# A change to a kernel

A Trainium2 kernel in Tile for eight cores. Each change is traced through the code before it is run; then its result is given, and at the end why.

## The inputs

From the reference program:

~~~python
kernel_name = 'mk_xattn_ffn_d1_seqx_r8_baec4b'
~~~

The reference program's inputs, by name, type and shape, before any split over the cores:

~~~text
x: bfloat16 [4, 256, 128]
ctx_1024: bfloat16 [4, 1601, 128]
L0_xattn_Wq: bfloat16 [128, 128]
L0_xattn_bq: bfloat16 [128]
L0_xattn_Wk: bfloat16 [128, 128]
L0_xattn_bk: bfloat16 [128]
L0_xattn_Wv: bfloat16 [128, 128]
L0_xattn_bv: bfloat16 [128]
L0_xattn_Wo: bfloat16 [128, 128]
L0_xattn_bo: bfloat16 [128]
L0_ffn_Wr: bfloat16 [8, 128]
L0_ffn_W1: bfloat16 [8, 128, 512]
L0_ffn_b1: bfloat16 [8, 512]
L0_ffn_Wo: bfloat16 [512, 128]
L0_ffn_bo: bfloat16 [128]
L0_ffn_gamma: bfloat16 [128]
L0_ffn_beta: bfloat16 [128]
~~~

## The kernel

This version passes the check below.

~~~python
from contextlib import ExitStack
from concourse import mybir
from concourse.masks import make_identity
A = mybir.AluOpType
AF = mybir.ActivationFunctionType
X = mybir.AxisListType.X
BF = mybir.dt.bfloat16
F32 = mybir.dt.float32
U32 = mybir.dt.uint32
NK = 1601
NC = 13
NKP = NC * 128
H = 16
TGT = 801.0
NCOUNT = 6
GROUPS = [(0, 6), (6, 6), (12, 4)]
STAGGER = 2.0
ON_ACT = [[0, 0, 1, 2, 2, 2], [1, 2, 2, 2, 1, 1], [1, 2, 1, 1, 1, 0]]
ON_PE = [[2, 3, 3, 3, 3, 3], [3, 3, 3, 2, 1, 0], [2, 1, 1, 0, 0, 0]]
def input_shard_spec():
    return {
        "x": (("core_a", "core_b"), "hbm", None),
        "ctx_1024": (("core_a", "core_b"), None, None),
    }
def kernel(tc, ins, outs):
    nc = tc.nc
    with (
        ExitStack() as ES,
        tc.sbuf_pool(name="cst", bufs=1) as C,
        tc.sbuf_pool(name="work", bufs=1) as W,
        tc.sbuf_pool(name="rot", bufs=3) as R,
    ):
        zer = C.tile([128, 512], BF, name="zer")
        nc.vector.memset(zer[:], 0.0)
        ctx = C.tile([128, NC, 128], BF, name="ctx")
        nc.vector.memset(ctx[:, 12, :], 0.0)
        cin = ins["ctx_1024"][0]
        nc.sync.dma_start(out=ctx[:, 0:12, :], in_=cin[0:1536, :].rearrange("(p c) d -> p c d", c=12))
        xt = C.tile([128, 128], BF, name="xt")
        nc.scalar.dma_start(out=xt[:], in_=ins["x"][0])
        wraw = C.tile([128, 4, 128], BF, name="wraw")
        wnames = ["L0_xattn_Wk", "L0_xattn_Wq", "L0_xattn_Wv", "L0_xattn_Wo"]
        nc.sync.dma_start(out=wraw[:, 0, :], in_=ins[wnames[0]][:, :])
        nc.sync.dma_start(out=ctx[0:65, 12, :], in_=cin[1536:1601, :])
        nc.scalar.dma_start(out=wraw[:, 1, :], in_=ins[wnames[1]][:, :])
        bq = C.tile([128, 1], BF, name="bq")
        nc.sync.dma_start(out=bq[:], in_=ins["L0_xattn_bq"][:].rearrange("(p o) -> p o", o=1))
        nc.sync.dma_start(out=wraw[:, 2, :], in_=ins[wnames[2]][:, :])
        nc.sync.dma_start(out=wraw[:, 3, :], in_=ins[wnames[3]][:, :])
        wr = C.tile([8, 128], BF, name="wr")
        nc.sync.dma_start(out=wr[:], in_=ins["L0_ffn_Wr"][:, :])
        bcs = C.tile([128, 4, 128], BF, name="bcs")
        for i, n in enumerate(["L0_xattn_bv", "L0_ffn_gamma", "L0_ffn_beta", "L0_xattn_bo"]):
            nc.sync.dma_start(out=bcs[:, i, :], in_=ins[n][:].rearrange("(o d) -> o d", o=1).broadcast_to([128, 128]))
        brow = C.tile([1, 128], BF, name="brow")
        nc.sync.dma_start(out=brow[:], in_=ins["L0_ffn_bo"][:].rearrange("(o d) -> o d", o=1))
        b1 = C.tile([8, 512], BF, name="b1")
        nc.sync.dma_start(out=b1[:], in_=ins["L0_ffn_b1"][:, :])
        w1 = C.tile([128, 8, 512], BF, name="w1")
        nc.sync.dma_start(out=w1[:], in_=ins["L0_ffn_W1"].rearrange("e d i -> d e i"))
        wo2 = C.tile([128, 4, 128], BF, name="wo2")
        nc.sync.dma_start(out=wo2[:], in_=ins["L0_ffn_Wo"].rearrange("(c p) d -> p c d", p=128))
        idb = C.tile([128, 128], BF, name="idb")
        make_identity(nc, idb[:])
        hmf = C.tile([128, 16], F32, name="hmf")
        nc.gpsimd.memset(hmf[:], 1.0)
        nc.gpsimd.affine_select(out=hmf[:], in_=hmf[:], compare_op=A.is_ge, fill=0.0, base=0,
                                pattern=[[-8, 16]], channel_multiplier=1)
        nc.gpsimd.affine_select(out=hmf[:], in_=hmf[:], compare_op=A.is_ge, fill=0.0, base=7,
                                pattern=[[8, 16]], channel_multiplier=-1)
        mhalf = C.tile([128, 1], F32, name="mhalf")
        nc.vector.memset(mhalf[:], -0.5)
        mone = C.tile([128, 1], F32, name="mone")
        nc.vector.memset(mone[:], -1.0)
        ones = C.tile([128, 128], BF, name="ones")
        nc.vector.memset(ones[:], 1.0)
        hmb = C.tile([128, 16], BF, name="hmb")
        negi = C.tile([128, 128], BF, name="negi")
        cT = C.tile([128, NKP], BF, name="cT")
        kT = C.tile([128, NKP], BF, name="kT")
        nc.vector.memset(kT[:, NK:NKP], 0.0)
        wT = C.tile([128, 4, 128], BF, name="wT")
        wkT, wqT, wvT, woT = (wT[:, i, :] for i in range(4))
        qT = W.tile([128, 128], BF, name="qT")
        qz = W.tile([128, 16, 128], BF, name="qz")
        kmean = W.tile([128, 1], F32, name="kmean")
        def head_mask(h, eng):
            eng.tensor_scalar(qz[:, h, :], qT[:], hmf[:, h:h + 1], None, op0=A.mult)
        bqf = W.tile([128, 1], F32, name="bqf")
        sums = W.tile([128, 1], F32, name="sums")
        mhl = W.tile([128, 2], BF, name="mhl")
        nkm = W.tile([128, 1], F32, name="nkm")
        xn = W.tile([128, 128], BF, name="xn")
        xnT = W.tile([128, 128], BF, name="xnT")
        ET = mybir.EngineType
        with tc.psum_pool(name="pro", bufs=1) as PP, tc.manual_schedule(engines={ET.PE, ET.DVE, ET.Activation}):
            warm = PP.tile([128, 512], F32, name="warm")
            qps = PP.tile([128, 512], F32, name="qps")
            mps = qps[:, 384:388]
            qpb = qps[:].bitcast(BF)
            wps = warm[:].bitcast(BF)
            cps = [PP.tile([128, 512], BF, name=f"cps{j}") for j in range(3)] + [wps[:, 512:640]]
            def flip(c):
                nc.tensor.transpose(cps[c // 4][:, (c % 4) * 128:(c % 4 + 1) * 128], ctx[:, c, :], idb[:])
            def kproj(lo, hi):
                kps = PP.tile([128, 512], F32, tag="kps", name="kps", bufs=3)
                nc.tensor.matmul(kps[:, 0:hi - lo], wkT, cT[:, lo:hi], start=True, stop=True)
                return kps
            for i in range(7):
                nc.tensor.matmul(warm[:], zer[:, 0:128], zer[:], start=True, stop=True)
            st1 = W.tile([128, 6], F32, name="l1s")
            ag = W.tile([128, 2], F32, name="l1a")
            rs = W.tile([128, 1], F32, name="l1r")
            nc.vector.bn_stats(out=st1[:], in_=xt[:])
            nc.vector.bn_aggr(out=ag[:], in_=st1[:])
            nc.vector.tensor_scalar(rs[:], ag[:, 1:2], 1e-5, None, op0=A.add)
            nc.gpsimd.tensor_tensor(rs[:], rs[:], mhalf[:], op=A.pow)
            nc.gpsimd.tensor_scalar(bqf[:], bq[:], 1.0, None, op0=A.mult)
            for c in range(4):
                flip(c)
            nc.scalar.copy(cT[:, 0:512], cps[0][:])
            nc.tensor.transpose(wps[:, 0:128], wraw[:, 0, :], idb[:])
            nc.vector.tensor_copy(wkT, wps[:, 0:128])
            for c in range(NC):
                nc.tensor.matmul(mps[:, 0:1], ctx[:, c, :], ones[:, 0:1], start=c == 0, stop=c == NC - 1)
            nc.vector.tensor_copy(sums[:], mps[:, 0:1])
            nc.vector.tensor_scalar(mhl[:, 0:1], sums[:], 1.0 / NK, None, op0=A.mult)
            nc.vector.scalar_tensor_tensor(mhl[:, 1:2], sums[:], 1.0 / NK, mhl[:, 0:1], op0=A.mult, op1=A.subtract)
            for c in range(4, 8):
                flip(c)
            nc.vector.tensor_copy(cT[:, 512:1024], cps[1][:])
            nc.tensor.matmul(mps[:, 2:4], wkT, mhl[:], start=True, stop=True)
            for c in range(8, 13):
                flip(c)
            nc.scalar.copy(cT[:, 1024:1536], cps[2][:])
            nc.vector.tensor_reduce(kmean[:], mps[:, 2:4], axis=X, op=A.add)
            nc.vector.tensor_scalar(xn[:], xt[:], ag[:, 0:1], rs[:, 0:1], op0=A.subtract, op1=A.mult)
            nc.vector.tensor_scalar(nkm[:], kmean[:], -1.0, None, op0=A.mult)
            nc.tensor.transpose(qpb[:, 0:128], wraw[:, 1, :], idb[:])
            nc.vector.tensor_copy(wqT, qpb[:, 0:128])
            k0 = kproj(0, 512)
            nc.scalar.activation(kT[:, 0:512], k0[:], AF.Identity, bias=nkm[:, 0:1])
            nc.tensor.transpose(qpb[:, 128:256], xn[:], idb[:])
            nc.vector.tensor_copy(xnT[:], qpb[:, 128:256])
            k1 = kproj(512, 1024)
            nc.vector.tensor_copy(cT[:, 1536:1664], cps[3][:, 0:128])
            nc.tensor.matmul(qps[:, 256:384], wqT, xnT[:], start=True, stop=True)
            nc.vector.tensor_scalar(kT[:, 512:1024], k1[:], kmean[:, 0:1], None, op0=A.subtract)
            nc.vector.tensor_scalar(qT[:], qps[:, 256:384], bqf[:, 0:1], 8.0 ** -0.5, op0=A.add, op1=A.mult)
            k2 = kproj(1024, 1536)
            nc.scalar.activation(kT[:, 1024:1536], k2[:], AF.Identity, bias=nkm[:, 0:1])
            head_mask(0, nc.vector)
            k3 = kproj(1536, NK)
            nc.vector.tensor_scalar(kT[:, 1536:NK], k3[:, 0:NK - 1536], kmean[:, 0:1], None, op0=A.subtract)
            for h in range(1, 5):
                head_mask(h, nc.vector)
            for h in range(5, H):
                head_mask(h, nc.gpsimd)
            nc.vector.tensor_copy(hmb[:], hmf[:])
        PB = ES.enter_context(tc.psum_pool(name="big", bufs=2, reuse_waits="tile"))
        PM = ES.enter_context(tc.psum_pool(name="misc", bufs=3, reuse_waits="tile"))
        PO = ES.enter_context(tc.psum_pool(name="acc", bufs=1, reuse_waits="tile"))
        nc.gpsimd.tensor_scalar(negi[:], idb[:], -1.0e30, None, op0=A.mult)
        y = C.tile([128, H, NKP], BF, name="y")
        nc.gpsimd.memset(y[:, :, NK:NKP], 0.0)
        def scores(h, split):
            for j in range(2):
                lo, hi = (0, 1024) if j == 0 else (1024, NK)
                yps = PB.tile([128, 1024], F32, tag="big", name="yps")
                for a in range(lo, hi, 512):
                    b = min(hi, a + 512)
                    nc.tensor.matmul(yps[:, a - lo:b - lo], qz[:, h, :], kT[:, a:b], start=True, stop=True)
                if split and j == 1:
                    nc.vector.tensor_copy(y[:, h, lo:hi], yps[:, 0:hi - lo])
                else:
                    nc.scalar.copy(y[:, h, lo:hi], yps[:, 0:hi - lo])
        half = C.tile([128, 1], F32, name="half")
        nc.gpsimd.memset(half[:], 0.5)
        kmz = W.tile([128, 16], BF, name="kmz")
        nc.gpsimd.tensor_scalar(kmz[:], hmf[:], kmean[:, 0:1], None, op0=A.mult)
        gram = W.tile([128, 128], BF, name="gram")
        t1 = W.tile([128, 128], BF, name="t1")
        cvb = W.tile([128, 128], BF, name="cvb")
        prod = W.tile([128, 128], BF, name="prod")
        sg = W.tile([128, 16], F32, name="sg")
        mu = W.tile([128, 16], F32, name="mu")
        def spread():
            gps = PM.tile([128, 512], F32, tag="m", name="gps")
            for c in range(NC):
                nc.tensor.matmul(gps[:, 0:128], ctx[:, c, :], ctx[:, c, :], start=c == 0, stop=c == NC - 1)
            nc.vector.tensor_scalar(gram[:], gps[:, 0:128], 1.0 / NK, None, op0=A.mult)
            t1p = PM.tile([128, 512], F32, tag="m", name="t1p")
            nc.tensor.matmul(t1p[:, 0:128], gram[:], wkT, start=True, stop=True)
            yield
            nc.vector.tensor_copy(t1[:], t1p[:, 0:128])
            cvp = PM.tile([128, 512], F32, tag="m", name="cvp")
            nc.tensor.matmul(cvp[:, 0:128], wkT, t1[:], start=True, stop=True)
            yield
            nc.vector.tensor_tensor(cvb[:].rearrange("p (h d) -> p h d", d=8),
                                    cvp[:, 0:128].rearrange("p (h d) -> p h d", d=8),
                                    hmf[:].rearrange("p (h o) -> p h o", o=1).broadcast_to([128, 16, 8]), op=A.mult)
            qcp = PM.tile([128, 512], F32, tag="m", name="qcp")
            nc.tensor.matmul(qcp[:, 0:128], cvb[:], qT[:], start=True, stop=True)
            yield
            nc.vector.tensor_tensor(prod[:], qcp[:, 0:128], qT[:], op=A.mult)
            s2p = PM.tile([128, 512], F32, tag="m", name="s2p")
            nc.tensor.matmul(s2p[:, 0:16], prod[:], hmb[:], start=True, stop=True)
            nc.tensor.matmul(s2p[:, 16:32], qT[:], kmz[:], start=True, stop=True)
            yield
            nc.vector.tensor_copy(mu[:], s2p[:, 16:32])
            yield
            nc.vector.tensor_tensor(sg[:], mu[:], mu[:], op=A.mult)
            yield
            nc.vector.tensor_tensor(sg[:], s2p[:, 0:16], sg[:], op=A.subtract)
            yield
            nc.vector.tensor_scalar(sg[:], sg[:], 1e-30, None, op0=A.max)
            bracket(0)
            bracket(1)
            bracket(2)
            yield
        vx = C.tile([128, NC, 16, 9], BF, name="vx")
        def values():
            wvp = PM.tile([128, 1024], BF, tag="m", name="wvp")
            for i in (2, 3):
                nc.tensor.transpose(wvp[:, (i - 2) * 128:(i - 1) * 128], wraw[:, i, :], idb[:])
            nc.scalar.copy(wT[:, 2:4, :], wvp[:, 0:256].rearrange("p (a b) -> p a b", a=2))
            nc.gpsimd.memset(vx[:, :, :, 8:9], 1.0)
            nc.gpsimd.memset(vx[64:128, 12, :, 8:9], 0.0)
            nc.gpsimd.memset(vx[64:65, 12, :, 8:9], 1.0)
            for j in range(2):
                n = 8 if j == 0 else 5
                vps = PB.tile([128, 1024], F32, tag="big", name="vps")
                for c in range(n):
                    cc = j * 8 + c
                    nc.tensor.matmul(vps[:, c * 128:(c + 1) * 128], cT[:, cc * 128:(cc + 1) * 128], wvT, start=True, stop=True)
                nc.scalar.copy(vx[:, j * 8:j * 8 + n, :, 0:8],
                               vps[:, 0:n * 128].rearrange("p (c h d) -> p c h d", c=n, h=16))
        iota = C.tile([128, 8], F32, name="iota")
        wom = W.tile([128, 8], BF, name="wom")
        lx = W.tile([128, 8], F32, name="lx")
        xf = W.tile([128, 128], F32, name="xf")
        def router_prep():
            for e in range(8):
                nc.gpsimd.memset(iota[:, e:e + 1], float(e))
            idf = C.tile([128, 128], F32, name="idf")
            nc.gpsimd.tensor_scalar(idf[:], idb[:], 1.0, None, op0=A.mult)
            wrm = W.tile([8, 1], F32, name="wrm")
            wrd = W.tile([8, 128], F32, name="wrd")
            nc.scalar.activation(wrd[:], wr[:], AF.Identity, scale=1.0 / 128, accum_out=wrm[:])
            wrc = W.tile([8, 128], F32, name="wrc")
            nc.gpsimd.tensor_scalar(wrc[:], wr[:], wrm[:, 0:1], None, op0=A.subtract)
            wrp = PM.tile([128, 512], F32, tag="m", name="wrp")
            nc.tensor.transpose(wrp[:, 0:8], wrc[:], idf[0:8, 0:8])
            wrT = W.tile([128, 8], F32, name="wrT")
            nc.scalar.copy(wrT[:], wrp[:, 0:8])
            wof = W.tile([128, 128], F32, name="wof")
            nc.gpsimd.tensor_scalar(wof[:], wraw[:, 3, :], 1.0, None, op0=A.mult)
            womp = PM.tile([128, 512], F32, tag="m", name="womp")
            nc.tensor.matmul(womp[:, 0:8], wof[:], wrT[:], start=True, stop=True)
            nc.scalar.copy(wom[:], womp[:, 0:8])
            nc.gpsimd.tensor_tensor(xf[:], xt[:], bcs[:, 3, :], op=A.add)
            xtp = PM.tile([128, 512], F32, tag="m", name="xtp")
            nc.tensor.transpose(xtp[:, 0:128], xf[:], idf[:])
            xbT = W.tile([128, 128], F32, name="xbT")
            nc.scalar.copy(xbT[:], xtp[:, 0:128])
            lxp = PM.tile([128, 512], F32, tag="m", name="lxp")
            nc.tensor.matmul(lxp[:, 0:8], xbT[:], wrT[:], start=True, stop=True)
            nc.scalar.copy(lx[:], lxp[:, 0:8])
        ops_ = PO.tile([128, 512], F32, tag="o", name="ops_")
        nc.tensor.matmul(ops_[:, 0:144], zer[:, 0:128], zer[:, 0:144], start=True, stop=False)
        st = []
        for h0, n in GROUPS:
            br = [W.tile([128, 2, n], F32, name=f"br{h0}_{k}") for k in range(3)]
            lo, hi, te = br
            nc.gpsimd.memset(te[:, 0, :], 0.0)
            nc.gpsimd.memset(lo[:, 1, :], TGT - 0.39894 * NK)
            nc.gpsimd.memset(hi[:, 1, :], TGT + 0.39894 * NK)
            st.append(dict(lo=lo, hi=hi, te=te, d=W.tile([128, 2, n], F32, name=f"d{h0}"),
                           pm=W.tile([128, 2, n], U32, name=f"pm{h0}")))
        def bracket(g):
            h0, n = GROUPS[g]
            nc.gpsimd.tensor_tensor(sg[:, h0:h0 + n], sg[:, h0:h0 + n], half[:].broadcast_to([128, n]), op=A.pow)
            nc.gpsimd.tensor_scalar(st[g]["lo"][:, 0, :], sg[:, h0:h0 + n], -1.0, None, op0=A.mult)
            nc.gpsimd.tensor_scalar(st[g]["hi"][:, 0, :], sg[:, h0:h0 + n], 1.0, None, op0=A.mult)
        def finish(h):
            for j in range(2):
                n = 7 if j == 0 else 6
                fps = PB.tile([128, 1024], F32, tag="big", name="fps")
                for c in range(n):
                    cc = j * 7 + c
                    nc.tensor.matmul(fps[:, c * 128:(c + 1) * 128], kT[:, cc * 128:(cc + 1) * 128],
                                     qz[:, h, :], start=True, stop=False)
                    nc.tensor.matmul(fps[:, c * 128:(c + 1) * 128],
                                     y[:, h, cc * 128:(cc + 1) * 128],
                                     negi[:], start=False, stop=True)
                pt = R.tile([128, 7, 128], BF, name="pt")
                nc.scalar.activation(pt[:, 0:n, :], fps[:, 0:n * 128].rearrange("p (c q) -> p c q", c=n), AF.Exp)
                for c in range(n):
                    cc = j * 7 + c
                    nc.tensor.matmul(ops_[:, h * 9:h * 9 + 9], pt[:, c, :], vx[:, cc, h, :],
                                     start=False, stop=False, skip_group_check=True)
        def count(g, p):
            s_ = st[g]
            lo, hi, te, d, pm = (s_[k] for k in ("lo", "hi", "te", "d", "pm"))
            h0, n = GROUPS[g]
            na, nm = ON_ACT[g][p], ON_PE[g][p]
            v = nc.vector
            sa = R.tile([128, 2], F32, name="sa", bufs=4) if na else None
            acc = PM.tile([128, 512], F32, tag="m", name="acc") if nm else None
            for k in range(na):
                i = n - na + k
                du = R.tile([128, NK], BF, name="adump", bufs=2)
                nc.scalar.activation(du[:], y[:, h0 + i, 0:NK], AF.Sign, scale=-1.0, bias=te[:, 0, i:i + 1],
                                     accum_out=sa[:, k:k + 1])
            def one(i):
                if i < nm:
                    mm = R.tile([128, NK], BF, name="mm", bufs=4)
                    v.tensor_scalar(mm[:], y[:, h0 + i, 0:NK], te[:, 0, i:i + 1], None, op0=A.is_lt)
                    for c in range(26):
                        w = min(64, NK - c * 64)
                        nc.tensor.matmul(acc[:, i * 64:i * 64 + w], idb[:], mm[:, c * 64:c * 64 + w],
                                         start=c == 0, stop=c == 25)
                else:
                    du = R.tile([128, NK], BF, name="dump")
                    v.tensor_scalar(du[:], y[:, h0 + i, 0:NK], te[:, 0, i:i + 1], 0.0, op0=A.is_lt, op1=A.add,
                                    accum_out=te[:, 1, i:i + 1])
            def gather():
                if nm:
                    v.tensor_reduce(te[:, 1, 0:nm], acc[:, 0:64 * nm].rearrange("p (k w) -> p k w", w=64),
                                    axis=X, op=A.add)
                if na:
                    v.tensor_scalar(te[:, 1, n - na:n], sa[:, 0:na], 0.5, 0.5 * NK, op0=A.mult, op1=A.add)
            def compare():
                v.tensor_scalar(pm[:, 0, :], te[:, 1, :], TGT, None, op0=A.is_ge)
                v.tensor_scalar(pm[:, 1, :], te[:, 1, :], TGT, None, op0=A.is_lt)
            pb = [pm[:, k:k + 1, :].broadcast_to([128, 2, n]) for k in range(2)]
            def narrow():
                v.copy_predicated(hi[:], pb[0], te[:])
                v.copy_predicated(lo[:], pb[1], te[:])
            steps = ([gather] if na or nm else []) + [compare, narrow]
            if p == NCOUNT - 1:
                steps += [lambda: v.tensor_tensor(d[:, 0, :], hi[:, 1, :], lo[:, 1, :], op=A.add),
                          lambda: v.tensor_scalar(pm[:, 0, :], d[:, 0, :], 2 * TGT, None, op0=A.is_gt),
                          lambda: v.copy_predicated(hi[:], pb[0], lo[:])]
                s_["te"] = hi
            else:
                def slope():
                    v.reciprocal(d[:, 1, :], d[:, 1, :])
                    v.scalar_tensor_tensor(d[:, 0, :], lo[:, 1, :], TGT, d[:, 0, :], op0=A.subtract, op1=A.mult)
                steps += [lambda: v.tensor_tensor(d[:], hi[:], lo[:], op=A.subtract), slope,
                          lambda: v.tensor_tensor(d[:, 0, :], d[:, 0, :], d[:, 1, :], op=A.mult),
                          lambda: v.tensor_tensor(te[:, 0, :], lo[:, 0, :], d[:, 0, :], op=A.subtract)]
            return [lambda i=i: one(i) for i in range(n - na)], steps
        events = [(p + g * STAGGER, g, p, 0) for g in range(len(GROUPS)) for p in range(NCOUNT)]
        for g, (_, n) in enumerate(GROUPS):
            events += [(NCOUNT - 1 + g * STAGGER + STAGGER * (i + 0.5) / n, g, NCOUNT, i) for i in range(n)]
        events.sort()
        with tc.manual_schedule(engines={ET.DVE}):
            todo = []
            sp = spread()
            todo += [(0, lambda: next(sp))] * 8
            for _, g, p, i in events:
                while p and any(t[0] == g for t in todo):
                    todo.pop(0)[1]()
                if (g, p) == (0, 1):
                    for h in range(GROUPS[1][0], H):
                        scores(h, False)
                if (g, p) == (1, 0):
                    values()
                if (g, p) == (1, 2):
                    router_prep()
                if p < NCOUNT:
                    passes, steps = count(g, p)
                else:
                    h = GROUPS[g][0] + i
                    t = st[g]["te"][:, 0, i:i + 1]
                    def mask():
                        nc.vector.tensor_scalar(y[:, h, 0:NK], y[:, h, 0:NK], t, None, op0=A.is_lt)
                        finish(h)
                    passes, steps = [mask], []
                for k, f in enumerate(passes):
                    if (g, p) == (0, 0):
                        scores(k, True)
                        if todo:
                            todo.pop(0)[1]()
                    f()
                    if todo:
                        todo.pop(0)[1]()
                todo += [(g, x) for x in steps]
            assert not todo
        with tc.manual_schedule(engines={ET.PE, ET.DVE}):
            wide = PB.tile([128, 1024], F32, tag="big", name="wide")
            def spin(n):
                for _ in range(n):
                    nc.tensor.matmul(wide[:, 0:512], zer[:, 0:128], zer[:], start=True, stop=True)
            nc.tensor.matmul(ops_[:, 0:144], zer[:, 0:128], zer[:, 0:144], start=False, stop=True)
            spin(4)
            o3 = ops_[:, 0:144].rearrange("p (h e) -> p h e", e=9)
            rden = W.tile([128, 16, 1], F32, name="rden")
            nc.vector.reciprocal(rden[:], o3[:, :, 8:9])
            on = W.tile([128, 16, 8], F32, name="on")
            nc.vector.tensor_tensor(on[:], o3[:, :, 0:8], rden[:].broadcast_to([128, 16, 8]), op=A.mult)
            ob = W.tile([128, 128], BF, name="ob")
            nc.vector.tensor_tensor(ob[:], on[:].rearrange("p h d -> p (h d)"), bcs[:, 0, :], op=A.add)
            otp = PM.tile([128, 512], F32, tag="m", name="otp")
            otb = otp[:].bitcast(BF)[:, 0:128]
            nc.tensor.transpose(otb, ob[:], idb[:])
            oT = W.tile([128, 128], BF, name="oT")
            nc.vector.tensor_copy(oT[:], otb)
            spin(1)
            lgp = PM.tile([128, 512], F32, tag="m", name="lgp")
            nc.tensor.matmul(lgp[:, 0:8], oT[:], wom[:], start=True, stop=True)
            aps = PM.tile([128, 512], F32, tag="m", name="aps")
            nc.tensor.matmul(aps[:, 0:128], oT[:], woT, start=True, stop=True)
            lg = W.tile([128, 8], F32, name="lg")
            x2 = W.tile([128, 128], F32, name="x2")
            mx = W.tile([128, 8], F32, name="mx")
            ix = W.tile([128, 8], U32, name="ix")
            oh = W.tile([128, 8], F32, name="oh")
            ohb = W.tile([128, 8], BF, name="ohb")
            dg = W.tile([128, 8, 128], BF, name="dg")
            s2 = W.tile([128, 6], F32, name="l2s")
            ag2 = W.tile([128, 2], F32, name="l2a")
            rs2 = W.tile([128, 1], F32, name="l2r")
            hb = W.tile([128, 128], BF, name="hb")
            hf = W.tile([128, 128], F32, name="hf")
            hl = W.tile([128, 128], BF, name="hl")
            nc.vector.tensor_tensor(lg[:], lgp[:, 0:8], lx[:], op=A.add)
            nc.vector.tensor_tensor(x2[:], aps[:, 0:128], xf[:], op=A.add)
            nc.vector.max(out=mx[:], in_=lg[:])
            nc.vector.bn_stats(out=s2[:], in_=x2[:])
            nc.vector.max_index(out=ix[:], in_max=mx[:], in_values=lg[:])
            nc.vector.bn_aggr(out=ag2[:], in_=s2[:])
            nc.vector.tensor_scalar(oh[:], iota[:], ix[:, 0:1], None, op0=A.is_equal)
            nc.vector.tensor_scalar(rs2[:], ag2[:, 1:2], 1e-5, None, op0=A.add)
            nc.gpsimd.tensor_tensor(rs2[:], rs2[:], mhalf[:], op=A.pow)
            nc.vector.tensor_scalar(ohb[:], iota[:], ix[:, 0:1], None, op0=A.is_equal)
            for e in range(4):
                nc.vector.tensor_scalar(dg[:, e, :], idb[:], oh[:, e:e + 1], None, op0=A.mult)
            for e in range(4, 8):
                nc.scalar.activation(dg[:, e, :], idb[:], AF.Copy, scale=oh[:, e:e + 1])
            ips = PM.tile([128, 512], F32, tag="m", name="ips")
            nc.tensor.matmul(ips[:], zer[:, 0:128], zer[:], start=True, stop=False)
            spin(3)
            o8p = PM.tile([128, 512], F32, tag="m", name="o8p")
            o8b = o8p[:].bitcast(BF)[0:8, 0:128]
            nc.tensor.transpose(o8b, ohb[:], idb[:])
            ohT = W.tile([8, 128], BF, name="ohT")
            nc.vector.tensor_copy(ohT[:], o8b)
            nc.vector.tensor_scalar(hb[:], x2[:], ag2[:, 0:1], rs2[:, 0:1], op0=A.subtract, op1=A.mult)
            nc.gpsimd.tensor_scalar(hf[:], x2[:], ag2[:, 0:1], rs2[:, 0:1], op0=A.subtract, op1=A.mult)
            nc.gpsimd.tensor_tensor(hl[:], hf[:], hb[:], op=A.subtract)
            for c in range(4):
                nc.tensor.matmul(ips[:, c * 128:(c + 1) * 128], b1[:, c * 128:(c + 1) * 128], ohT[:], start=False,
                                 stop=False, skip_group_check=True)
            spin(3)
            hm = W.tile([128, 8, 128], BF, name="hm")
            for j in range(2):
                hmp = PM.tile([128, 512], F32, tag="m", name="hmp") if j else PB.tile([128, 1024], F32, tag="big", name="hmp")
                for e in range(4):
                    nc.tensor.matmul(hmp[:, e * 128:(e + 1) * 128], hb[:], dg[:, 4 * j + e, :], start=True, stop=True)
                (nc.scalar.copy if j else nc.vector.tensor_copy)(
                    hm[:, 4 * j:4 * j + 4, :], hmp[:, 0:512].rearrange("p (e q) -> p e q", e=4))
            yps2 = PO.tile([128, 512], F32, tag="o", name="yps2")
            nc.tensor.matmul(yps2[:, 0:128], ones[0:1, :], brow[:], start=True, stop=False)
            nc.tensor.matmul(yps2[:, 0:128], idb[:], hb[:], start=False, stop=False)
            spin(2)
            for e in range(8):
                for c in range(4):
                    nc.tensor.matmul(ips[:, c * 128:(c + 1) * 128], w1[:, e, c * 128:(c + 1) * 128], hm[:, e, :],
                                     start=False, stop=False, skip_group_check=True)
            nc.tensor.matmul(ips[:, 0:8], zer[:, 0:128], zer[:, 0:8], start=False, stop=True)
            nc.tensor.matmul(yps2[:, 0:128], idb[:], hl[:], start=False, stop=False)
            spin(2)
            gl = W.tile([128, 4, 128], BF, name="gl")
            for j in range(2):
                nc.scalar.activation(gl[:, 2 * j:2 * j + 2, :],
                                     ips[:, j * 256:(j + 1) * 256].rearrange("p (c q) -> p c q", c=2), AF.Gelu)
            for c in range(4):
                nc.tensor.matmul(yps2[:, 0:128], gl[:, c, :], wo2[:, c, :], start=False, stop=c == 3)
            xb = W.tile([128, 128], F32, name="xb")
            nc.gpsimd.tensor_tensor(xb[:], x2[:], bcs[:, 2, :], op=A.add)
            s3 = W.tile([128, 6], F32, name="l3s")
            ag3 = W.tile([128, 2], F32, name="l3a")
            rs3 = W.tile([128, 1], F32, name="l3r")
            nc.vector.bn_stats(out=s3[:], in_=yps2[:, 0:128])
            nc.vector.bn_aggr(out=ag3[:], in_=s3[:])
            nc.vector.tensor_scalar(rs3[:], ag3[:, 1:2], 1e-12, None, op0=A.add)
            nc.gpsimd.tensor_tensor(rs3[:], rs3[:], mhalf[:], op=A.pow)
            z = W.tile([128, 128], F32, name="z")
            nc.vector.scalar_tensor_tensor(z[:], yps2[:, 0:128], ag3[:, 0:1], bcs[:, 1, :], op0=A.subtract, op1=A.mult)
            mine = W.tile([128, 128], BF, name="mine")
            nc.vector.scalar_tensor_tensor(mine[:], z[:], rs3[:, 0:1], xb[:], op0=A.mult, op1=A.add)
        every = W.tile([128, 8, 128], BF, name="every")
        with tc.collective(replica_groups=[list(range(8))], shared_outs=[every[:]], sems=1) as cc:
            (recv,) = cc.sems
            cc.remote_dma_broadcast_einops(every[:], mine[:], remote_sem=recv, repeat="R p f -> S p R f")
            cc.wait_inc(recv, 16, acquire=[every[:]])
        nc.sync.dma_start(out=outs[0].rearrange("b s d -> (b s) d").rearrange("(r p) d -> p r d", p=128), in_=every[:])
~~~

## The check

Each version is built for the chip and then run in the instruction-level simulator with its race detector on. The run must end, and the outputs must be finite and agree with the reference within bounds. A version can fail by a data race, a semaphore race, a deadlock, NaN or inf, wrong values, a read of memory that it has not written, or a refusal by the build. The simulator fills memory that was never written with NaN and refuses most reads of bytes that still belong to an earlier tile. Tile gives a tile its slot at its first write; tiles of one tag take their slots in the order in which the code first writes them, while other ready work may be reordered; a deadlock over slots is found when the kernel is built.

## Change 1, to the kernel above

~~~diff
--- before.py
+++ after.py
@@ -14,9 +14,10 @@
 TGT = 801.0
 NCOUNT = 6
 GROUPS = [(0, 6), (6, 6), (12, 4)]
-STAGGER = 2.0
+STAGGER = 1.5
 ON_ACT = [[0, 0, 1, 2, 2, 2], [1, 2, 2, 2, 1, 1], [1, 2, 1, 1, 1, 0]]
-ON_PE = [[2, 3, 3, 3, 3, 3], [3, 3, 3, 2, 1, 0], [2, 1, 1, 0, 0, 0]]
+ON_PE = [[2, 2, 2, 2, 2, 2], [2, 2, 2, 2, 0, 0], [0, 0, 0, 0, 0, 0]]
+FAST = {(0, 0), (2, 3), (2, 4), (2, 5)}
 def input_shard_spec():
     return {
         "x": (("core_a", "core_b"), "hbm", None),
@@ -157,8 +158,8 @@
             for h in range(5, H):
                 head_mask(h, nc.gpsimd)
             nc.vector.tensor_copy(hmb[:], hmf[:])
-        PB = ES.enter_context(tc.psum_pool(name="big", bufs=2, reuse_waits="tile"))
-        PM = ES.enter_context(tc.psum_pool(name="misc", bufs=3, reuse_waits="tile"))
+        PB = ES.enter_context(tc.psum_pool(name="big", bufs=3, reuse_waits="tile"))
+        PM = ES.enter_context(tc.psum_pool(name="misc", bufs=1, reuse_waits="tile"))
         PO = ES.enter_context(tc.psum_pool(name="acc", bufs=1, reuse_waits="tile"))
         nc.gpsimd.tensor_scalar(negi[:], idb[:], -1.0e30, None, op0=A.mult)
         y = C.tile([128, H, NKP], BF, name="y")
@@ -270,12 +271,14 @@
         nc.tensor.matmul(ops_[:, 0:144], zer[:, 0:128], zer[:, 0:144], start=True, stop=False)
         st = []
         for h0, n in GROUPS:
-            br = [W.tile([128, 2, n], F32, name=f"br{h0}_{k}") for k in range(3)]
-            lo, hi, te = br
+            sl = W.tile([128, 2, 2, n], F32, name=f"sl{h0}")
+            te = W.tile([128, 2, n], F32, name=f"te{h0}")
             nc.gpsimd.memset(te[:, 0, :], 0.0)
-            nc.gpsimd.memset(lo[:, 1, :], TGT - 0.39894 * NK)
-            nc.gpsimd.memset(hi[:, 1, :], TGT + 0.39894 * NK)
-            st.append(dict(lo=lo, hi=hi, te=te, d=W.tile([128, 2, n], F32, name=f"d{h0}"),
+            nc.gpsimd.memset(sl[:, 0, 1, :], TGT + 0.39894 * NK)
+            nc.gpsimd.memset(sl[:, 1, 1, :], TGT - 0.39894 * NK)
+            st.append(dict(sl=sl, hi=sl[:, 0], lo=sl[:, 1], te=te, d=W.tile([128, 2, n], F32, name=f"d{h0}"),
+                           xx=W.tile([128, 2, 2, n], F32, name=f"xx{h0}"), yy=W.tile([128, 2, 2, n], F32, name=f"yy{h0}"),
+                           mk=W.tile([128, 3, n], F32, name=f"mk{h0}"), u=W.tile([128, n], F32, name=f"u{h0}"),
                            pm=W.tile([128, 2, n], U32, name=f"pm{h0}")))
         def bracket(g):
             h0, n = GROUPS[g]
@@ -301,7 +304,8 @@
                                      start=False, stop=False, skip_group_check=True)
         def count(g, p):
             s_ = st[g]
-            lo, hi, te, d, pm = (s_[k] for k in ("lo", "hi", "te", "d", "pm"))
+            lo, hi, te, d, pm, sl, xx, yy, mk, u = (
+                s_[k] for k in ("lo", "hi", "te", "d", "pm", "sl", "xx", "yy", "mk", "u"))
             h0, n = GROUPS[g]
             na, nm = ON_ACT[g][p], ON_PE[g][p]
             v = nc.vector
@@ -335,21 +339,48 @@
                 v.tensor_scalar(pm[:, 1, :], te[:, 1, :], TGT, None, op0=A.is_lt)
             pb = [pm[:, k:k + 1, :].broadcast_to([128, 2, n]) for k in range(2)]
             def narrow():
-                v.copy_predicated(hi[:], pb[0], te[:])
-                v.copy_predicated(lo[:], pb[1], te[:])
+                v.copy_predicated(hi, pb[0], te[:])
+                v.copy_predicated(lo, pb[1], te[:])
             steps = ([gather] if na or nm else []) + [compare, narrow]
             if p == NCOUNT - 1:
                 steps += [lambda: v.tensor_tensor(d[:, 0, :], hi[:, 1, :], lo[:, 1, :], op=A.add),
                           lambda: v.tensor_scalar(pm[:, 0, :], d[:, 0, :], 2 * TGT, None, op0=A.is_gt),
-                          lambda: v.copy_predicated(hi[:], pb[0], lo[:])]
+                          lambda: v.copy_predicated(hi, pb[0], lo)]
                 s_["te"] = hi
             else:
                 def slope():
                     v.reciprocal(d[:, 1, :], d[:, 1, :])
                     v.scalar_tensor_tensor(d[:, 0, :], lo[:, 1, :], TGT, d[:, 0, :], op0=A.subtract, op1=A.mult)
-                steps += [lambda: v.tensor_tensor(d[:], hi[:], lo[:], op=A.subtract), slope,
+                steps += [lambda: v.tensor_tensor(d[:], hi, lo, op=A.subtract), slope,
                           lambda: v.tensor_tensor(d[:, 0, :], d[:, 0, :], d[:, 1, :], op=A.mult),
                           lambda: v.tensor_tensor(te[:, 0, :], lo[:, 0, :], d[:, 0, :], op=A.subtract)]
+            b2 = lambda ap: ap.rearrange("p (k o) g -> p k o g", o=1).broadcast_to([128, 2, 2, n])
+            w = nc.gpsimd
+            def pool_a():
+                gather()
+                w.tensor_scalar(mk[:, 1, :], te[:, 1, :], TGT, None, op0=A.is_lt)
+                w.tensor_scalar(mk[:, 0:3:2, :], te[:, 1:2, :].broadcast_to([128, 2, n]), TGT, None, op0=A.is_ge)
+                w.tensor_tensor(yy[:], sl[:], b2(mk[:, 1:3, :]), op=A.mult)
+                w.tensor_tensor(xx[:], te[:].rearrange("p (o k) g -> p o k g", o=1).broadcast_to([128, 2, 2, n]),
+                                b2(mk[:, 0:2, :]), op=A.mult)
+                w.tensor_tensor(sl[:], xx[:], yy[:], op=A.add)
+                if p < NCOUNT - 1:
+                    w.tensor_tensor(d[:], hi, lo, op=A.subtract)
+                    w.tensor_scalar(u[:], lo[:, 1, :], -TGT, None, op0=A.add)
+                    w.tensor_tensor(u[:], u[:], d[:, 0, :], op=A.mult)
+                else:
+                    w.tensor_tensor(u[:], hi[:, 1, :], lo[:, 1, :], op=A.add)
+                    w.tensor_scalar(mk[:, 0, :], u[:], 2 * TGT, None, op0=A.is_le)
+                    w.tensor_scalar(mk[:, 1, :], u[:], 2 * TGT, None, op0=A.is_gt)
+                    w.tensor_tensor(xx[:], sl[:], b2(mk[:, 0:2, :]), op=A.mult)
+                    w.tensor_tensor(te[:], xx[:, 0], xx[:, 1], op=A.add)
+            def pool_b():
+                v.reciprocal(d[:, 1, :], d[:, 1, :])
+                w.tensor_tensor(u[:], u[:], d[:, 1, :], op=A.mult)
+                w.tensor_tensor(te[:, 0, :], lo[:, 0, :], u[:], op=A.subtract)
+            if (g, p) not in FAST:
+                steps = [pool_a] + ([lambda: None, pool_b] if p < NCOUNT - 1 else [])
+                s_["te"] = te
             return [lambda i=i: one(i) for i in range(n - na)], steps
         events = [(p + g * STAGGER, g, p, 0) for g in range(len(GROUPS)) for p in range(NCOUNT)]
         for g, (_, n) in enumerate(GROUPS):
~~~

### Trace

1. The diff in order.
 - Constants: `STAGGER` 2.0 to 1.5, new `ON_PE` counts, and a new `FAST` set of (group, pass) pairs.
 - Pools: `PB` ("big") goes from 2 to 3 slots of [128,1024] F32, and `PM` ("misc", tag "m") from 3 slots to 1.
 - Group state: `lo` and `hi` become slices of one tile `sl` [128,2,2,n]. New tiles are `xx`, `yy`, `mk`, `u`.
 - `count`: unpacks the new names; `hi`/`lo` lose their `[:]`.
 - New `pool_a`, `pool_b` run narrowing on gpsimd for pairs outside `FAST`, and set `s_["te"] = te`.

2. `STAGGER`. Do the events still come in a workable order? Times are p + 1.5g: (0,0) at 0, (0,1) at 1, (1,0) at 1.5, (0,2) at 2, (1,1) at 2.5, (0,3) and (2,0) at 3. `scores` for heads 6..15 is traced at (0,1), before group 1's first count. `spread()` yields eight times and eight `next(sp)` entries exist, all keyed 0. Event (0,0) has 6 passes and up to 12 pops, so `bracket` for all groups is traced before (0,1). Order of trace is sound.

3. PSUM space. "big" takes 4096 bytes per partition per slot, two banks, times 3 = 6 banks. "misc" takes 1 bank and "acc" 1 bank. The Trainium skill's page on PSUM gives 8 banks of 2 KiB per partition, so the sum is exactly 8. It fits once the prologue pool "pro" has closed.

4. State tiles. `sl[:, 0]` is [128,2,n], so `hi[:, 1, :]` and `st[g]["lo"][:, 0, :]` index as before. Who writes each half? `sl[:,0,1]` and `sl[:,1,1]` come from the memsets, `sl[:,0,0]` and `sl[:,1,0]` from `bracket`, `te[:,0]` from a memset, `te[:,1]` from accumulators or `gather`. For group 0 pass 0, na=0 and nm=2: `gather` writes columns 0:2 and `one(2..5)` writes 2:6. All six columns are written before `compare`.

5. `pool_a` arithmetic. `mk[:,0]` and `mk[:,2]` are "count ≥ TGT", `mk[:,1]` is "count < TGT". `yy` multiplies `sl` row 0 (hi) by mk1 and row 1 (lo) by mk2, so hi is kept when count < TGT and lo when count ≥ TGT. `xx` multiplies `te` by mk0 for hi and mk1 for lo. That is the same selection as `copy_predicated`. On the last pass, `sl` times (≤, >) picks hi or lo into `te`, matching the predicated copy. Values are finite at this point, so multiplying by 0 brings in no NaN. gpsimd touches only SBUF here; the PSUM read of `acc` stays in `gather` on `nc.vector`. `gather` is skip-safe when na and nm are both 0. Legal and consistent.

6. `PM` with one slot, in the count loop. Can `acc` and spread's tiles share one slot? Event (0,0): `count(0,0)` creates `acc` with nm = `ON_PE[0][0]` = 2, but its slot comes at its first write.
 - k=0: `scores(0, True)`, then a pop runs `next(sp)`: `gps` is written and read by the `gram` scaling, then `t1p` is written. `t1p` waits for the release of `gps`, which DVE gives at `gram`.
 - `f()` is `one(0)`: DVE writes `mm`, PE writes `acc[:, 0:64]`, the first write of `acc`. It needs `t1p` released.
 - A second pop runs `next(sp)`: DVE copies `t1` from `t1p`, releasing it; then `cvp` gets its first write, `nc.tensor.matmul(cvp[:, 0:128], wkT, t1[:], ...)`.

7. When is `acc` released? Its last reader is `v.tensor_reduce(te[:, 1, 0:nm], acc[:, 0:64 * nm]...)` in `gather`. (0,0) is in `FAST`, so `gather` stands in `steps`, which joins `todo` only after all passes: `todo += [(g, x) for x in steps]`. So DVE reaches `gather` after every pass of the event.

8. What does DVE do before that? At k=1 the next pop runs `next(sp)` number three: `nc.vector.tensor_tensor(cvb[:]..., cvp[:, 0:128]..., ...)`, reading `cvp`. The block is `tc.manual_schedule(engines={ET.DVE})`, so DVE keeps traced order: `cvb` stands before `gather`. The cycle is: `cvb` waits for the `cvp` matmul; that matmul waits for the one "m" slot held by `acc`; `acc` is freed only after `gather`; `gather` stands behind `cvb` on DVE.

9. Can reordering break it? PE is not manual there, so might `cvp` be written first? Tiles of one tag are first written in code order, and `acc` in `one(0)` precedes `cvp`. Even with only `cvp` written before `acc`, `qcp` and `s2p` would still follow `acc`, and their DVE readers also precede `gather`. With three slots, `acc` held one while the chain `t1p`, `cvp`, `qcp`, `s2p` turned over in the others. That room is gone.

10. The tail as a second test. `ips` is first written by `nc.tensor.matmul(ips[:], zer...)` and read last by the Gelu activations. Between them `o8p`, of the same tag, is written by a PE transpose, and PE is manual in that block. The transpose needs the slot of `ips`; the later matmuls into `ips` stand behind the transpose on PE, and Gelu needs those. That is a second cycle, independent of the count loop. The `hmp` of j=1 also asks for "m" while `ips` is live.

11. Other places. `lgp` then `aps` works with one slot, since the `lg` addition on DVE needs nothing from `aps`. `values` and `router_prep` use each "m" tile and release it in turn. `yps2` on tag "o" follows the last read of `ops_`. None of these adds a fault.

12. Weighing. The gpsimd arithmetic, shapes and bank total hold. The slot cycle at (0,0) follows from fixed DVE order and one slot of tag "m", and the tail repeats it with fixed PE order. Both are met on every schedule, and slot deadlocks are found when the kernel is built, before any value exists. The forecast is a deadlock.

Verdict before the run: it deadlocks (chance of passing: 3 in 100).

### Result

The version deadlocked.

~~~text
concourse.bass_interp.DeadlockException: Deadlock detected!
Tile cvp_383 (needed by I-384, InstMatmult from kernel.py::198) is waiting for a slot of tag 'm' of pool 'misc' (bufs=1); all of that tag's slots are held by acc_328.
Tile yps_471 (needed by I-472, InstMatmult from kernel.py::173) is waiting for a slot of tag 'big' of pool 'big' (bufs=3); all of that tag's slots are held by yps_432, yps_444, yps_465.
If the tiles on a line above must be live at the same time, raise bufs= for their tag or give some of them another tag.
Core 0, ins I-393, InstTensorTensor from kernel.py::200 deadlocked waiting for instruction I-384, InstMatmult from kernel.py::198 to complete in instruction I-393
Core 0, ins I-395, InstMatmult from kernel.py::204 deadlocked waiting for instruction I-393, InstTensorTensor from kernel.py::200 to complete in instruction I-395
Core 0, ins I-395, InstMatmult from kernel.py::204 deadlocked waiting for instruction I-384, InstMatmult from kernel.py::198 to start in instruction I-395
Core 0, ins I-397, InstTensorScalarPtr from kernel.py::322 deadlocked waiting for instruction I-393, InstTensorTensor from kernel.py::200 to start in instruction I-397
Core 0, ins I-398, InstMatmult from kernel.py::325 deadlocked waiting for instruction I-397, InstTensorScalarPtr from kernel.py::322 to complete in instruction I-398
Core 0, ins I-399, InstMatmult from kernel.py::325 deadlocked waiting for instruction I-397, InstTensorScalarPtr from kernel.py::322 to complete in instruction I-399
Core 0, ins I-399, InstMatmult from kernel.py::325 deadlocked waiting for instruction I-398, InstMatmult from kernel.py::325 to start in instruction I-399
Core 0, ins I-400, InstMatmult from kernel.py::325 deadlocked waiting for instruction I-399, InstMatmult from kernel.py::325 to start in instruction I-400
Core 0, ins I-401, InstMatmult from kernel.py::325 deadlocked waiting for instruction I-397, 
~~~

## Trying a fix

Steps 6 to 9 found this cycle: cvp_383 is wanted by matmul I-384, acc_328 holds the slot, and I-393 is the `cvb` multiply. Moving `acc` to tag "big" leaves "m" to the chain; `ips`, step 10's case, moves likewise, keeping the new slot counts.

~~~diff
--- before.py
+++ after.py
@@ -311,5 +311,5 @@
             v = nc.vector
             sa = R.tile([128, 2], F32, name="sa", bufs=4) if na else None
-            acc = PM.tile([128, 512], F32, tag="m", name="acc") if nm else None
+            acc = PB.tile([128, 512], F32, tag="big", name="acc") if nm else None
             for k in range(na):
                 i = n - na + k
@@ -471,5 +471,5 @@
             for e in range(4, 8):
                 nc.scalar.activation(dg[:, e, :], idb[:], AF.Copy, scale=oh[:, e:e + 1])
-            ips = PM.tile([128, 512], F32, tag="m", name="ips")
+            ips = PB.tile([128, 512], F32, tag="big", name="ips")
             nc.tensor.matmul(ips[:], zer[:, 0:128], zer[:], start=True, stop=False)
             spin(3)
~~~

In code order "m" now needs one slot at a time, apart from `lgp` and `aps`, which overlap there but work with one slot (step 11). Tag "big" needs three: at most one `acc` each for groups 0 and 1, plus one `yps`, `vps` or `fps`; in the tail `wide`, `ips` and the first `hmp`. Group 2 has no `acc`. The bank total stays 8. That count has no slack, and the gpsimd narrowing has not yet run, so a hidden fault there is the main risk. Chance of passing: 85 in 100.

The patched version passed the check.

The run confirms that `acc` and `ips` in tag "big" pass the check; the patched version was not run on a chip. The patch cures the fault and keeps 3 and 1 slots. It gives up a "big" slot for scores while `acc` lives. Putting `PB` back to 2 and `PM` to 3 is another place. "plus one `yps`, `vps` or `fps`" overstates: in code order two live `acc` never meet one; only the tail reaches three. The `ips` hunk was not tested alone.

## Why change 1 failed

The deciding rule, slots given at first write in code order, comes from the stated check; the holder comes from the message. Three slots protected these lines before: `acc` held one and spread's tiles turned over in the other two.

On a chip. The build stops while the instructions are being ordered, so no program exists and nothing reaches a chip.

The trace in hindsight. The forecast was right, by the real cause. Steps 6 to 8 decided it.

Step 4 holds on a recount: in group 0 pass 0 `gather` writes columns 0:2 and `one(2..5)` writes 2:6, six columns in all.

Step 9's order claim rests on the check's rule and is borne out. Step 10's second cycle, `ips` against `o8p`, was not shown by a run; the patched version moves `ips` to "big", so it does not have it. The patched version passed with the gpsimd narrowing in use, so step 5's arithmetic kept the outputs within the check's bounds.

To carry over. When a change cuts a tag's `bufs`, walk the code order and count the tiles of the tag that are live at each first write, with uses deferred to a list such as `todo` placed where they are traced. Where the slots are all held, check whether the last use of every holder waits, by data or by an ordered engine, for the tile that asks. If so, no slot can come free; if one holder's last use does not, and is not itself stuck behind another such cycle, the tile only waits.
